# A change to a kernel

A Trainium2 kernel in Tile. Each change is traced through the code before it is run; then its result is given, and at the end why.

## The inputs

From the reference program:

~~~python
kernel_name = 'mk_xattn_ffn_d1_seqx_r2_b63e39'
~~~

The reference program's inputs, by name, type and shape:

~~~text
x: float32 [8, 1024, 1024]
ctx_2048: float32 [8, 64, 1024]
mask_BxS2_bk0: bool [8, 64]
L0_ffn_factors: float32 [8, 1024, 1024]
L0_ffn_bias: float32 [1024]
~~~

## The kernel

This version passes the check below.

~~~python
import math
from contextlib import ExitStack
import concourse.bass as bass
import concourse.tile as tile
from concourse import mybir
from concourse.bass import ts
from concourse.masks import make_identity
from concourse._compat import with_exitstack
F32 = mybir.dt.float32
AF = mybir.ActivationFunctionType
ALU = mybir.AluOpType
AX = mybir.AxisListType
EPS = 1e-5
NEG = 1e30
@with_exitstack
def kernel_body(
    ctx: ExitStack,
    tc: tile.TileContext,
    x: bass.AP,
    mem: bass.AP,
    mask: bass.AP,
    factors: bass.AP,
    bias: bass.AP,
    out: bass.AP,
):
    nc = tc.nc
    P = 128
    B, S, D = x.shape
    M = mem.shape[1]
    R = factors.shape[0]
    Q = 32
    NA = P // Q
    DA = D // NA
    NC = DA // Q
    KH = NC // 2
    H = D // 2
    G = 4 * P
    NG = B * S // G
    GPB = S // G
    ISR = 1.0 / math.sqrt(R)
    xf = x.flatten_outer_dims()
    of = out.flatten_outer_dims()
    ctx.enter_context(tc.manual_schedule())
    const = ctx.enter_context(tc.tile_pool(name="const", bufs=1))
    xpool = ctx.enter_context(tc.tile_pool(name="xpool", bufs=12))
    big = ctx.enter_context(tc.tile_pool(name="big", bufs=9))
    work = ctx.enter_context(tc.tile_pool(name="work", bufs=1))
    small = ctx.enter_context(tc.tile_pool(name="small", bufs=3))
    psum = ctx.enter_context(tc.tile_pool(name="psum", bufs=4, space=bass.MemoryType.PSUM))
    spare = []
    def bank(name: str, tag: str = "ps"):
        if tag == "ps" and spare:
            spare.append(spare.pop(0))
            tag = spare[0]
        return psum.tile([P, 512], F32, tag=tag, name=name, bufs=4 if tag == "ps" else 2)
    def big_tile(shape, name: str):
        return big.tile(shape, F32, tag="big", name=name)
    ident = const.tile([P, P], F32, name="ident")
    make_identity(nc, ident)
    neghalf = const.tile([P, 4], F32, name="neghalf")
    nc.gpsimd.memset(neghalf, -0.5)
    mask_raw = const.tile([P, B, M], mask.dtype, name="mask_raw")
    maskf = const.tile([P, B, M], F32, name="maskf")
    valid = const.tile([P, B], F32, name="valid")
    bias_bc = const.tile([P, D], F32, name="bias_bc")
    st = {}
    def load_memory(b: int, eng):
        m = work.tile([P, D], F32, tag="mem", name=f"mem_{b}")
        eng.dma_start(m[:M], mem[b])
        eng.dma_start(m[M:], mem[b])
        st["mem", b] = m
    def centre_memory(b: int, eng):
        m = st["mem", b]
        mc = xpool.tile([P, D], F32, tag="x", name=f"memc_{b}")
        msum = small.tile([P, 1], F32, tag="msum", name=f"msum_{b}")
        nc.scalar.activation(mc[:M], m[:M], AF.Copy, accum_out=msum[:M])
        mneg = small.tile([P, 1], F32, tag="mneg", name=f"mneg_{b}")
        nc.gpsimd.tensor_scalar_mul(mneg[:M], msum[:M], -1.0 / D)
        nc.scalar.activation(mc[:M], m[:M], AF.Identity, bias=mneg[:M])
        mb = work.tile([P, M // Q, DA], F32, tag="memb", name=f"memb_{b}")
        for a in range(NA):
            for g in range(M // Q):
                eng.dma_start(mb[ts(a, Q), g, :], mc[ts(g, Q), ts(a, DA)])
        st["memb", b] = mb
    def transpose_memory(b: int):
        mT = work.tile([P, NC, M], F32, tag="memT", name=f"memT_{b}")
        mb = st.pop(("memb", b)).rearrange("p g (i c) -> p g c i", i=Q)
        nc.vector.transpose(mT.rearrange("p c (g j) -> p g c j", j=Q), mb)
        st["memT", b] = mT
    def load_blocks(g: int, eng):
        for h in range(2):
            xb = big_tile([P, 8, DA], f"xb_{g}_{h}")
            t0 = g * G + h * 2 * P
            for a in range(NA):
                eng.dma_start(
                    xb[ts(a, Q)],
                    xf[t0 : t0 + 2 * P, ts(a, DA)].rearrange("(t j) d -> j t d", j=Q),
                )
            st["xb", g, h] = xb
    def load_rows(g: int, eng):
        for t in range(4):
            xt = xpool.tile([P, D], F32, tag="x", name=f"x_{g}_{t}")
            eng.dma_start(xt, xf[ts(4 * g + t, P), :])
            st["x", g, t] = xt
    def row_sums(g: int):
        s1 = small.tile([P, 4], F32, tag="s1", name=f"sum_{g}")
        junk = work.tile([P, D], F32, tag="junk", name=f"junk_{g}")
        for t in range(4):
            nc.scalar.activation(junk, st["x", g, t], AF.Copy, accum_out=s1[:, t : t + 1])
        nmean = small.tile([P, 4], F32, tag="nmean", name=f"nmean_{g}")
        nc.gpsimd.tensor_scalar_mul(nmean, s1, -1.0 / D)
        st["nmean", g] = nmean
    def row_squares(g: int):
        nmean = st.pop(("nmean", g))
        ss = small.tile([P, 4], F32, tag="ss", name=f"ss_{g}")
        junk = work.tile([P, D], F32, tag="junk", name=f"junk2_{g}")
        for t in range(4):
            nc.scalar.activation(
                junk, st["x", g, t], AF.Square, bias=nmean[:, t : t + 1], accum_out=ss[:, t : t + 1]
            )
        rs = small.tile([P, 4], F32, tag="rs", name=f"rs_{g}")
        nc.gpsimd.tensor_scalar_add(rs, ss, D * EPS)
        nc.gpsimd.tensor_tensor(rs, rs, neghalf, ALU.pow)
        st["rs", g] = rs
    def transpose_blocks(g: int, h: int):
        xb = st["xb", g, h]
        xT = big_tile([P, NC, 8 * Q], f"xT_{g}_{h}")
        nc.vector.transpose(
            xT.rearrange("p c (t j) -> p t c j", j=Q), xb.rearrange("p t (i c) -> p t c i", i=Q)
        )
        st["xb", g, h] = xT
    def scores(g: int):
        mT = st["memT", g // GPB]
        ps = bank(f"scT_{g}")
        for c in range(NC):
            for h in range(2):
                nc.tensor.matmul(
                    ps[ts(h, M), : 2 * P],
                    mT[:, c, :],
                    st["xb", g, h][:, c, :],
                    start=(c == 0),
                    stop=(c == NC - 1),
                )
        scT = work.tile([P, 2 * P], F32, tag="scT", name=f"scTs_{g}")
        nc.scalar.copy(scT, ps[:, : 2 * P])
        st.pop(("xb", g, 0)), st.pop(("xb", g, 1))
        st["scT", g] = scT
    def scores_back(g: int):
        scT = st.pop(("scT", g))
        ps = bank(f"sc_{g}")
        for q in range(2):
            nc.tensor.transpose(ps[:, ts(q, P)], scT[:, ts(q, P)], ident)
        st["sc", g] = ps
    def softmax(g: int):
        b = g // GPB
        sc = st.pop(("sc", g))[:, : 2 * P].rearrange("p (q h m) -> p q h m", q=2, h=2)
        rs = st.pop(("rs", g)).rearrange("p (h q) -> p q h", h=2)
        s = work.tile([P, 2, 2, M], F32, tag="sm", name=f"sm_{g}")
        nc.vector.tensor_tensor(
            s, sc, rs.unsqueeze(3).broadcast_to([P, 2, 2, M]), ALU.mult
        )
        s4 = s.rearrange("p q h m -> p (q h) m")
        nc.vector.tensor_tensor(
            s4, s4, maskf[:, b, :].unsqueeze(1).broadcast_to([P, 4, M]), ALU.add
        )
        nmax = small.tile([P, 4], F32, tag="nmax", name=f"nmax_{g}")
        nc.vector.tensor_reduce(nmax, s4, AX.X, ALU.max, negate=True)
        e = work.tile([P, 4, M], F32, tag="e", name=f"e_{g}")
        den = small.tile([P, 4], F32, tag="den", name=f"den_{g}")
        for k in range(4):
            nc.scalar.activation(
                e[:, k], s4[:, k], AF.Exp, bias=nmax[:, k : k + 1], accum_out=den[:, k : k + 1]
            )
        st["e", g], st["den", g] = e, den
    def weights_back(g: int):
        b = g // GPB
        e = st.pop(("e", g)).rearrange("p k m -> p (k m)")
        rden = small.tile([P, 4], F32, tag="rden", name=f"rden_{g}")
        nc.vector.reciprocal(rden, st.pop(("den", g)))
        st["rden", g] = rden
        ps = bank(f"eTp_{g}")
        for q in range(2):
            nc.tensor.transpose(ps[:, ts(q, P)], e[:, ts(q, P)], ident)
        eT = work.tile([P, 2, P], F32, tag="eT", name=f"eT_{g}")
        nc.scalar.mul(eT.rearrange("p q t -> p (q t)"), ps[:, : 2 * P], valid[:, b : b + 1])
        st["eT", g] = eT
    def read_out(g: int, q: int):
        m = st["mem", g // GPB]
        eT = st["eT", g]
        for n in range(2):
            for h in range(2):
                ps = bank(f"ro_{g}_{q}_{n}_{h}")
                nc.tensor.matmul(
                    ps, eT[ts(h, M), q, :], m[ts(h, M), ts(n, H)], start=True, stop=True
                )
                st["ro", g, q, n, h] = ps
    def residual(g: int, q: int):
        rden = st["rden", g]
        for n in range(2):
            for h in range(2):
                xt = st["x", g, 2 * h + q][:, ts(n, H)]
                k = 2 * q + h
                nc.vector.scalar_tensor_tensor(
                    xt, st.pop(("ro", g, q, n, h)), rden[:, k : k + 1], xt, ALU.mult, ALU.add
                )
    def norm_stats(g: int, q: int):
        mv = small.tile([P, 2, 2], F32, tag="mv", name=f"mv_{g}_{q}")
        for h in range(2):
            xt = st["x", g, 2 * h + q]
            stats = small.tile([P, 2, 6], F32, tag="stats", name=f"st_{g}_{q}_{h}")
            for n in range(2):
                nc.vector.bn_stats(stats[:, n, :], xt[:, ts(n, H)])
            nc.vector.bn_aggr(mv[:, h, :], stats)
        rstd = small.tile([P, 2], F32, tag="rstd", name=f"rstd_{g}_{q}")
        nc.gpsimd.tensor_scalar_add(rstd, mv[:, :, 1], EPS)
        nc.gpsimd.tensor_tensor(rstd, rstd, neghalf[:, :2], ALU.pow)
        nb = small.tile([P, 2], F32, tag="nb", name=f"nb_{g}_{q}")
        nc.gpsimd.tensor_tensor(nb, mv[:, :, 0], rstd, ALU.mult)
        nc.gpsimd.tensor_scalar_mul(nb, nb, -1.0)
        st["norm", g, q] = rstd, nb
    def normalize(g: int, q: int):
        rstd, nb = st.pop(("norm", g, q))
        h2 = big_tile([P, 2, D], f"h_{g}_{q}")
        for h in range(2):
            nc.scalar.activation(
                h2[:, h, :],
                st["x", g, 2 * h + q],
                AF.Identity,
                bias=nb[:, h : h + 1],
                scale=rstd[:, h : h + 1],
            )
        st["h", g, q] = h2
    def add_bias(g: int, q: int):
        for h in range(2):
            xt = st["x", g, 2 * h + q]
            nc.gpsimd.tensor_add(xt, xt, bias_bc)
    def relayout(g: int, q: int, eng):
        h2 = st.pop(("h", g, q))
        hb = big_tile([P, 2, 4, DA], f"hb_{g}_{q}")
        for t in range(4):
            for a in range(NA):
                eng.dma_start(hb[ts(a, Q), :, t, :], h2[ts(t, Q), :, ts(a, DA)])
        st["hb", g, q] = hb
    def transpose_rows(g: int, q: int):
        hb = st.pop(("hb", g, q))
        hT = big_tile([P, 2, NC, P], f"hT_{g}_{q}")
        for h in range(2):
            nc.vector.transpose(
                hT[:, h].rearrange("p c (t j) -> p t c j", j=Q),
                hb[:, h].rearrange("p t (i c) -> p t c i", i=Q),
            )
        st["hT", g, q] = hT
    def combine_rows(g: int, q: int, which=(1, 2, 4, 3)):
        hT = st["hT", g, q]
        a11, a12 = hT[:, 0, :KH], hT[:, 0, KH:]
        a21, a22 = hT[:, 1, :KH], hT[:, 1, KH:]
        if which[0] == 1:
            s1, s2, s4 = (
                work.tile([P, KH, P], F32, tag=f"s_{k}", name=f"s{k}_{g}_{q}") for k in (1, 2, 4)
            )
            st["ops", g, q] = {
                1: (a11, "b11"),
                5: (s1, "t1"),
                6: (s2, "t2"),
                3: (s4, "b22"),
                7: (a21, "t3"),
                2: (a12, "b21"),
                4: (a22, "t4"),
            }
            st["s", g, q] = s1, s2, s4
        s1, s2, s4 = st["s", g, q]
        for k in which:
            if k == 1:
                nc.vector.tensor_add(s1, a21, a22)
            if k == 2:
                nc.vector.tensor_sub(s2, s1, a11)
            if k == 4:
                nc.vector.tensor_sub(s4, a12, s2)
            if k == 3:
                nc.vector.tensor_sub(a21, a11, a21)
    wq = {}
    UNITS = [(1, "u", True), (5, "v", True), (6, "u", False), (3, "v", False),
             (7, "u", False), (2, "z", True), (4, "u", False)]
    GIVES = {1: (0, 0), 5: (1, 1), 6: (0, 1), 3: (0, 1), 7: (1, 1), 2: (0, 0), 4: (1, 0)}
    def product(g: int, q: int, u: int):
        p, key, first = UNITS[u]
        lhs, rhs = st["ops", g, q][p]
        if first:
            st["y", g, q, key] = bank(f"y{key}_{g}_{q}", "ps" if key == "z" else key)
        ps = st["y", g, q, key]
        for c in range(KH):
            nc.tensor.matmul(
                ps,
                lhs[:, c, :],
                wq[rhs][:, c, :],
                start=(first and c == 0),
                stop=(c == KH - 1),
                skip_group_check=True,
            )
    def give(g: int, q: int, u: int):
        p, key, _ = UNITS[u]
        h, n = GIVES[p]
        xt = st["x", g, 2 * h + q][:, ts(n, H)]
        nc.vector.scalar_tensor_tensor(xt, st["y", g, q, key], ISR, xt, ALU.mult, ALU.add)
    def store(g: int, q: int, eng):
        for h in range(2):
            t = 2 * h + q
            eng.dma_start(of[ts(4 * g + t, P), :], st.pop(("x", g, t)))
    for key in ("b11", "t2", "b22", "b21", "t1", "t3", "t4"):
        wq[key] = const.tile([P, KH, H], F32, name=key)
    QUADS = [("b11", "t2"), ("b21", "b22")]
    NS = NC // 2
    def load_factor(step: int, r: int):
        f = big_tile([P, 2, D], f"f_{step}_{r}")
        nc.sync.dma_start(
            f, factors[r].rearrange("(p c) e -> p c e", c=NC)[:, 2 * step : 2 * step + 2, :]
        )
        return f
    def sum_on_pe(f, first: bool, last: bool, banks):
        for c in range(2):
            for n in range(2):
                nc.tensor.matmul(banks[c, n], ident, f[:, c, ts(n, H)], start=first, stop=last)
    def combine_factors(step: int):
        c = slice(2 * (step % 2), 2 * (step % 2) + 2)
        w = {key: tile[:, c, :] for key, tile in wq.items()}
        if step < 2:
            nc.vector.tensor_sub(w["t1"], w["t2"], w["b11"])
        else:
            nc.vector.tensor_sub(w["t3"], w["b22"], wq["t2"][:, c, :])
            nc.vector.tensor_sub(w["t2"], w["b22"], w["t1"])
            nc.vector.tensor_sub(w["t4"], w["b21"], w["t2"])
    nc.scalar.dma_start(
        mask_raw.rearrange("p b m -> p (b m)"),
        mask.rearrange("b m -> (b m)").partition_broadcast(P),
    )
    load_memory(0, nc.scalar)
    load_blocks(0, nc.sync)
    load_rows(0, nc.scalar)
    nc.scalar.dma_start(bias_bc, bias.partition_broadcast(P))
    nc.vector.tensor_copy(maskf, mask_raw)
    nc.vector.tensor_reduce(valid, maskf, AX.X, ALU.max)
    nc.vector.tensor_scalar(maskf, maskf, NEG, -NEG, ALU.mult, ALU.add)
    done = set()
    def unit(g: int, q: int, u: int):
        product(g, q, u)
        give(g, q, u)
        done.add((g, q, u))
    def beside(i: int, s: int):
        if (i, s) == (0, 0):
            centre_memory(0, nc.scalar)
            row_sums(0)
            transpose_blocks(0, 0)
            transpose_blocks(0, 1)
        if (i, s) == (0, 1):
            transpose_memory(0)
            row_squares(0)
        if (i, s) == (0, 2):
            scores(0)
        if (i, s) == (0, 3):
            scores_back(0)
            softmax(0)
        if (i, s) == (1, 0):
            weights_back(0)
            read_out(0, 0)
            residual(0, 0)
        if (i, s) == (1, 1):
            norm_stats(0, 0)
            read_out(0, 1)
            normalize(0, 0)
            relayout(0, 0, nc.sync)
            residual(0, 1)
        if (i, s) == (1, 2):
            norm_stats(0, 1)
            normalize(0, 1)
            add_bias(0, 0)
            relayout(0, 1, nc.scalar)
        if (i, s) == (1, 3):
            transpose_rows(0, 0)
            add_bias(0, 1)
        if (i, s) == (2, 0):
            combine_rows(0, 0)
            unit(0, 0, 0)
            transpose_rows(0, 1)
        if (i, s) == (2, 1):
            unit(0, 0, 1)
        if (i, s) == (2, 2):
            combine_rows(0, 1, (1,))
            unit(0, 1, 0)
            load_blocks(1, nc.sync)
        if (i, s) == (2, 3):
            unit(0, 1, 1)
            load_rows(1, nc.scalar)
        if (i, s) == (3, 1):
            transpose_blocks(1, 0)
            row_sums(1)
        if (i, s) == (3, 2):
            transpose_blocks(1, 1)
            row_squares(1)
    for step in range(NS):
        left, right = (wq[key][:, 2 * (step % 2) : 2 * (step % 2) + 2, :] for key in QUADS[step // 2])
        sums = {(c, n): bank(f"sum_{step}_{c}_{n}") for c in range(2) for n in range(2)}
        first = None
        for s in range(4):
            f = load_factor(step, s)
            fp = load_factor(step, 4 + s)
            sum_on_pe(fp, s == 0, s == 3, sums)
            if s == 0:
                first = f
            else:
                for n, w in enumerate((left, right)):
                    nc.vector.tensor_add(w, (first if s == 1 else f)[:, :, ts(n, H)], f[:, :, ts(n, H)] if s == 1 else w)
            spare[:] = ["u", "v"]
            beside(step, s)
            spare.clear()
        for n, w in enumerate((left, right)):
            for c in range(2):
                nc.vector.tensor_add(w[:, c, :], sums[c, n], w[:, c, :])
        combine_factors(step)
    for g in range(NG):
        n, m = g + 1, g + 2
        more, most = n < NG, m < NG
        bn = n // GPB
        if g > 0:
            store(g - 1, 1, nc.sync)
        if most:
            load_blocks(m, nc.sync)
            load_rows(m, nc.sync)
        for k in range(14):
            q, u = divmod(k, 7)
            if (g, q, u) not in done:
                product(g, q, u)
            if k == 0:
                if g > 0:
                    combine_rows(g, 0, (4, 3))
                if more:
                    scores(n)
            if k == 1:
                if g > 0:
                    transpose_rows(g, 1)
                if more:
                    scores_back(n)
            if k == 2 and more:
                softmax(n)
            if k == 3:
                if more:
                    weights_back(n)
                if g > 0:
                    combine_rows(g, 1, (1, 2))
            if k == 4:
                if more:
                    read_out(n, 0)
                if most:
                    row_sums(m)
                combine_rows(g, 1, (4, 3) if g > 0 else (2, 4, 3))
                if g > 0:
                    add_bias(g, 1)
            if k == 5 and more:
                residual(n, 0)
            if k == 6 and more:
                norm_stats(n, 0)
                read_out(n, 1)
            if k == 7:
                store(g, 0, nc.sync)
                if more:
                    normalize(n, 0)
                    relayout(n, 0, nc.sync)
                    residual(n, 1)
                if m % GPB == 0 and most:
                    load_memory(m // GPB, nc.sync)
            if k == 8 and more:
                norm_stats(n, 1)
                add_bias(n, 0)
                normalize(n, 1)
                relayout(n, 1, nc.sync)
            if k == 9 and most:
                transpose_blocks(m, 0)
                row_squares(m)
                if m % GPB == 0:
                    centre_memory(m // GPB, nc.sync)
            if k == 10 and most:
                transpose_blocks(m, 1)
            if k == 12 and more:
                transpose_rows(n, 0)
            if k == 13:
                if more:
                    combine_rows(n, 0, (1, 2))
                if most and m % GPB == 0:
                    transpose_memory(m // GPB)
            if (g, q, u) not in done:
                give(g, q, u)
    store(NG - 1, 1, nc.sync)
_INS = ["x", "ctx_2048", "mask_BxS2_bk0", "L0_ffn_factors", "L0_ffn_bias"]
_OUTS = [((8, 1024, 1024), "float32")]
def kernel(**inputs):
    import numpy as _np
    import concourse.bacc as _bacc
    import concourse.tile as _tile
    from concourse import mybir as _mybir
    from concourse.bass_utils import run_bass_kernel_spmd as _run
    nc = _bacc.Bacc("TRN2", target_bir_lowering=False, num_devices=1)
    arrays, args = {}, []
    for name in _INS:
        a = _np.ascontiguousarray(inputs[name])
        arrays[f"in_{name}_dram"] = a
        args.append(nc.dram_tensor(f"in_{name}_dram", a.shape, _mybir.dt.from_np(a.dtype), kind="ExternalInput").ap())
    for i, (shape, dtype) in enumerate(_OUTS):
        dt = _mybir.dt.from_np(_np.dtype(dtype))
        args.append(nc.dram_tensor(f"out_{i}_dram", shape, dt, kind="ExternalOutput").ap())
    with _tile.TileContext(nc) as tc:
        kernel_body(tc, *args)
    r = _run(nc, [arrays], core_ids=[0])
    got = tuple(r.results[0][f"out_{i}_dram"] for i in range(len(_OUTS)))
    return got[0]
~~~

## The check

Each version is built for the chip and then run in the instruction-level simulator with its race detector on. The run must end, and the outputs must be finite and agree with the reference within bounds. A version can fail by a data race, a semaphore race, a deadlock, NaN or inf, wrong values, a read of memory that it has not written, or a refusal by the build. The simulator fills memory that was never written with NaN and refuses most reads of bytes that still belong to an earlier tile. Tile gives a tile its slot at its first write; tiles of one tag take their slots in the order in which the code first writes them, while other ready work may be reordered; a deadlock over slots is found when the kernel is built.

## Change 1, to the kernel above

~~~diff
--- before.py
+++ after.py
@@ -46,13 +46,14 @@
     big = ctx.enter_context(tc.tile_pool(name="big", bufs=9))
     work = ctx.enter_context(tc.tile_pool(name="work", bufs=1))
     small = ctx.enter_context(tc.tile_pool(name="small", bufs=3))
-    psum = ctx.enter_context(tc.tile_pool(name="psum", bufs=4, space=bass.MemoryType.PSUM))
-    spare = []
-    def bank(name: str, tag: str = "ps"):
-        if tag == "ps" and spare:
-            spare.append(spare.pop(0))
-            tag = spare[0]
-        return psum.tile([P, 512], F32, tag=tag, name=name, bufs=4 if tag == "ps" else 2)
+    psum = ctx.enter_context(tc.tile_pool(name="psum", bufs=1, space=bass.MemoryType.PSUM))
+    COMMON = ["ps0", "ps1", "ps2", "ps3"]
+    ring = list(COMMON)
+    def bank(name: str, tag: str = ""):
+        if not tag:
+            ring.append(ring.pop(0))
+            tag = ring[-1]
+        return psum.tile([P, 512], F32, tag=tag, name=name)
     def big_tile(shape, name: str):
         return big.tile(shape, F32, tag="big", name=name)
     ident = const.tile([P, P], F32, name="ident")
@@ -69,7 +70,7 @@
         eng.dma_start(m[:M], mem[b])
         eng.dma_start(m[M:], mem[b])
         st["mem", b] = m
-    def centre_memory(b: int, eng):
+    def centre_memory(b: int):
         m = st["mem", b]
         mc = xpool.tile([P, D], F32, tag="x", name=f"memc_{b}")
         msum = small.tile([P, 1], F32, tag="msum", name=f"msum_{b}")
@@ -77,15 +78,14 @@
         mneg = small.tile([P, 1], F32, tag="mneg", name=f"mneg_{b}")
         nc.gpsimd.tensor_scalar_mul(mneg[:M], msum[:M], -1.0 / D)
         nc.scalar.activation(mc[:M], m[:M], AF.Identity, bias=mneg[:M])
-        mb = work.tile([P, M // Q, DA], F32, tag="memb", name=f"memb_{b}")
-        for a in range(NA):
-            for g in range(M // Q):
-                eng.dma_start(mb[ts(a, Q), g, :], mc[ts(g, Q), ts(a, DA)])
-        st["memb", b] = mb
+        st["memc", b] = mc
     def transpose_memory(b: int):
+        mc = st.pop(("memc", b))
+        ps = bank(f"memTp_{b}")
+        for c in range(NC):
+            nc.tensor.transpose(ps[:, ts(c, M)], mc[:M, c::NC], ident[:M, :M])
         mT = work.tile([P, NC, M], F32, tag="memT", name=f"memT_{b}")
-        mb = st.pop(("memb", b)).rearrange("p g (i c) -> p g c i", i=Q)
-        nc.vector.transpose(mT.rearrange("p c (g j) -> p g c j", j=Q), mb)
+        nc.scalar.copy(mT.rearrange("p c m -> p (c m)"), ps)
         st["memT", b] = mT
     def load_blocks(g: int, eng):
         for h in range(2):
@@ -129,6 +129,26 @@
             xT.rearrange("p c (t j) -> p t c j", j=Q), xb.rearrange("p t (i c) -> p t c i", i=Q)
         )
         st["xb", g, h] = xT
+    def transpose_rows_pe(src, n: int, banks_of: int, put):
+        for c0 in range(0, NC, banks_of):
+            ps = bank("tp")
+            for c in range(banks_of):
+                for t in range(n):
+                    nc.tensor.transpose(ps[:, ts(c * n + t, P)], src[t][:, c0 + c :: NC], ident)
+            nc.scalar.copy(put(c0), ps)
+    def transpose_x_pe(g: int, h: int):
+        xT = big_tile([P, NC, 2 * P], f"xT_{g}_{h}")
+        flat = xT.rearrange("p c t -> p (c t)")
+        rows = [st["x", g, 2 * h + t] for t in range(2)]
+        transpose_rows_pe(rows, 2, 2, lambda c0: flat[:, c0 * 2 * P : (c0 + 2) * 2 * P])
+        st["xb", g, h] = xT
+    def transpose_h_pe(g: int, q: int):
+        h2 = st.pop(("h", g, q))
+        hT = big_tile([P, 2, NC, P], f"hT_{g}_{q}")
+        for h in range(2):
+            flat = hT[:, h].rearrange("p c t -> p (c t)")
+            transpose_rows_pe([h2[:, h]], 1, 4, lambda c0: flat[:, c0 * P : (c0 + 4) * P])
+        st["hT", g, q] = hT
     def scores(g: int):
         mT = st["memT", g // GPB]
         ps = bank(f"scT_{g}")
@@ -218,13 +238,17 @@
         nc.gpsimd.tensor_tensor(nb, mv[:, :, 0], rstd, ALU.mult)
         nc.gpsimd.tensor_scalar_mul(nb, nb, -1.0)
         st["norm", g, q] = rstd, nb
-    def normalize(g: int, q: int):
+    def normalize(g: int, q: int, chunks: bool = True):
         rstd, nb = st.pop(("norm", g, q))
         h2 = big_tile([P, 2, D], f"h_{g}_{q}")
         for h in range(2):
+            src, dst = st["x", g, 2 * h + q], h2[:, h, :]
+            if chunks:
+                src = src.rearrange("p (a i c) -> p a c i", a=NA, c=NC)
+                dst = dst.rearrange("p (a c i) -> p a c i", a=NA, c=NC)
             nc.scalar.activation(
-                h2[:, h, :],
-                st["x", g, 2 * h + q],
+                dst,
+                src,
                 AF.Identity,
                 bias=nb[:, h : h + 1],
                 scale=rstd[:, h : h + 1],
@@ -247,7 +271,7 @@
         for h in range(2):
             nc.vector.transpose(
                 hT[:, h].rearrange("p c (t j) -> p t c j", j=Q),
-                hb[:, h].rearrange("p t (i c) -> p t c i", i=Q),
+                hb[:, h].rearrange("p t (c i) -> p t c i", i=Q),
             )
         st["hT", g, q] = hT
     def combine_rows(g: int, q: int, which=(1, 2, 4, 3)):
@@ -286,7 +310,7 @@
         p, key, first = UNITS[u]
         lhs, rhs = st["ops", g, q][p]
         if first:
-            st["y", g, q, key] = bank(f"y{key}_{g}_{q}", "ps" if key == "z" else key)
+            st["y", g, q, key] = bank(f"y{key}_{g}_{q}", "" if key == "z" else f"{key}{q}")
         ps = st["y", g, q, key]
         for c in range(KH):
             nc.tensor.matmul(
@@ -334,9 +358,7 @@
         mask.rearrange("b m -> (b m)").partition_broadcast(P),
     )
     load_memory(0, nc.scalar)
-    load_blocks(0, nc.sync)
-    load_rows(0, nc.scalar)
-    nc.scalar.dma_start(bias_bc, bias.partition_broadcast(P))
+    load_rows(0, nc.sync)
     nc.vector.tensor_copy(maskf, mask_raw)
     nc.vector.tensor_reduce(valid, maskf, AX.X, ALU.max)
     nc.vector.tensor_scalar(maskf, maskf, NEG, -NEG, ALU.mult, ALU.add)
@@ -346,80 +368,97 @@
         give(g, q, u)
         done.add((g, q, u))
     def beside(i: int, s: int):
+        if (i, s) == (0, -1):
+            centre_memory(0)
+            transpose_memory(0)
+            transpose_x_pe(0, 0)
+            transpose_x_pe(0, 1)
+            scores(0)
+            row_sums(0)
+            row_squares(0)
         if (i, s) == (0, 0):
-            centre_memory(0, nc.scalar)
-            row_sums(0)
-            transpose_blocks(0, 0)
-            transpose_blocks(0, 1)
+            scores_back(0)
         if (i, s) == (0, 1):
-            transpose_memory(0)
-            row_squares(0)
+            softmax(0)
+            nc.scalar.dma_start(bias_bc, bias.partition_broadcast(P))
         if (i, s) == (0, 2):
-            scores(0)
-        if (i, s) == (0, 3):
-            scores_back(0)
-            softmax(0)
-        if (i, s) == (1, 0):
             weights_back(0)
             read_out(0, 0)
             residual(0, 0)
-        if (i, s) == (1, 1):
+        if (i, s) == (0, 3):
             norm_stats(0, 0)
             read_out(0, 1)
-            normalize(0, 0)
-            relayout(0, 0, nc.sync)
             residual(0, 1)
+        if (i, s) == (1, 0):
+            normalize(0, 0, False)
+            norm_stats(0, 1)
+            transpose_h_pe(0, 0)
+        if (i, s) == (1, 1):
+            add_bias(0, 0)
+            normalize(0, 1, False)
+            transpose_h_pe(0, 1)
         if (i, s) == (1, 2):
-            norm_stats(0, 1)
-            normalize(0, 1)
-            add_bias(0, 0)
-            relayout(0, 1, nc.scalar)
+            combine_rows(0, 0)
+            load_rows(1, nc.sync)
         if (i, s) == (1, 3):
-            transpose_rows(0, 0)
             add_bias(0, 1)
         if (i, s) == (2, 0):
-            combine_rows(0, 0)
             unit(0, 0, 0)
-            transpose_rows(0, 1)
+            unit(0, 0, 1)
         if (i, s) == (2, 1):
-            unit(0, 0, 1)
+            combine_rows(0, 1, (1,))
+            transpose_x_pe(1, 0)
         if (i, s) == (2, 2):
-            combine_rows(0, 1, (1,))
+            transpose_x_pe(1, 1)
+            row_sums(1)
+        if (i, s) == (2, 3):
+            scores(1)
+            row_squares(1)
+        if (i, s) == (3, 0):
+            scores_back(1)
+            softmax(1)
+        if (i, s) == (3, 1):
+            weights_back(1)
+            read_out(1, 0)
+            residual(1, 0)
+        if (i, s) == (3, 2):
+            norm_stats(1, 0)
+            read_out(1, 1)
+            normalize(1, 0)
+            relayout(1, 0, nc.scalar)
+            residual(1, 1)
+        if (i, s) == (3, 3):
+            norm_stats(1, 1)
+            normalize(1, 1)
+            relayout(1, 1, nc.scalar)
             unit(0, 1, 0)
-            load_blocks(1, nc.sync)
-        if (i, s) == (2, 3):
             unit(0, 1, 1)
-            load_rows(1, nc.scalar)
-        if (i, s) == (3, 1):
-            transpose_blocks(1, 0)
-            row_sums(1)
-        if (i, s) == (3, 2):
-            transpose_blocks(1, 1)
-            row_squares(1)
     for step in range(NS):
-        left, right = (wq[key][:, 2 * (step % 2) : 2 * (step % 2) + 2, :] for key in QUADS[step // 2])
-        sums = {(c, n): bank(f"sum_{step}_{c}_{n}") for c in range(2) for n in range(2)}
-        first = None
+        c2 = slice(2 * (step % 2), 2 * (step % 2) + 2)
+        w2 = [wq[key][:, c2, :] for key in QUADS[step // 2]]
+        sums = {(c, n): bank(f"sum_{step}_{c}_{n}", COMMON[2 * c + n]) for c in range(2) for n in range(2)}
+        ring[:] = ["u0", "v0", "u1", "v1"] if step < 2 else ["u1", "v1"]
+        beside(step, -1)
+        before = None
         for s in range(4):
             f = load_factor(step, s)
             fp = load_factor(step, 4 + s)
             sum_on_pe(fp, s == 0, s == 3, sums)
-            if s == 0:
-                first = f
-            else:
-                for n, w in enumerate((left, right)):
-                    nc.vector.tensor_add(w, (first if s == 1 else f)[:, :, ts(n, H)], f[:, :, ts(n, H)] if s == 1 else w)
-            spare[:] = ["u", "v"]
+            if s > 0:
+                for n, w in enumerate(w2):
+                    nc.vector.tensor_add(w, w if before is None else before[:, :, ts(n, H)], f[:, :, ts(n, H)])
+            before = f if s == 0 else None
             beside(step, s)
-            spare.clear()
-        for n, w in enumerate((left, right)):
+        for n, w in enumerate(w2):
             for c in range(2):
                 nc.vector.tensor_add(w[:, c, :], sums[c, n], w[:, c, :])
         combine_factors(step)
+    ring[:] = COMMON
     for g in range(NG):
         n, m = g + 1, g + 2
         more, most = n < NG, m < NG
-        bn = n // GPB
+        attend = more and n > 1
+        fresh = most and m % GPB == 0
         if g > 0:
             store(g - 1, 1, nc.sync)
         if most:
@@ -432,60 +471,61 @@
             if k == 0:
                 if g > 0:
                     combine_rows(g, 0, (4, 3))
-                if more:
+                if attend:
                     scores(n)
             if k == 1:
                 if g > 0:
                     transpose_rows(g, 1)
-                if more:
+                if attend:
                     scores_back(n)
-            if k == 2 and more:
+            if k == 2 and attend:
                 softmax(n)
             if k == 3:
-                if more:
+                if attend:
                     weights_back(n)
                 if g > 0:
                     combine_rows(g, 1, (1, 2))
             if k == 4:
-                if more:
+                if attend:
                     read_out(n, 0)
                 if most:
                     row_sums(m)
                 combine_rows(g, 1, (4, 3) if g > 0 else (2, 4, 3))
                 if g > 0:
                     add_bias(g, 1)
-            if k == 5 and more:
+            if k == 5 and attend:
                 residual(n, 0)
-            if k == 6 and more:
+            if k == 6 and attend:
                 norm_stats(n, 0)
                 read_out(n, 1)
             if k == 7:
+                if fresh:
+                    load_memory(m // GPB, nc.sync)
                 store(g, 0, nc.sync)
-                if more:
+                if attend:
                     normalize(n, 0)
                     relayout(n, 0, nc.sync)
                     residual(n, 1)
-                if m % GPB == 0 and most:
-                    load_memory(m // GPB, nc.sync)
             if k == 8 and more:
-                norm_stats(n, 1)
+                if attend:
+                    norm_stats(n, 1)
                 add_bias(n, 0)
-                normalize(n, 1)
-                relayout(n, 1, nc.sync)
+                if attend:
+                    normalize(n, 1)
+                    relayout(n, 1, nc.sync)
             if k == 9 and most:
                 transpose_blocks(m, 0)
+                if fresh:
+                    centre_memory(m // GPB)
                 row_squares(m)
-                if m % GPB == 0:
-                    centre_memory(m // GPB, nc.sync)
             if k == 10 and most:
                 transpose_blocks(m, 1)
+            if k == 11 and fresh:
+                transpose_memory(m // GPB)
             if k == 12 and more:
                 transpose_rows(n, 0)
-            if k == 13:
-                if more:
-                    combine_rows(n, 0, (1, 2))
-                if most and m % GPB == 0:
-                    transpose_memory(m // GPB)
+            if k == 13 and more:
+                combine_rows(n, 0, (1, 2))
             if (g, q, u) not in done:
                 give(g, q, u)
     store(NG - 1, 1, nc.sync)
~~~

### Trace

**Step 1, the hunks in order.**
- PSUM pool: tag "ps" (4 bufs) and tags "u", "v" (2 each) become eight one-slot tags: ps0..ps3, u0, v0, u1, v1. `bank` rotates a list `ring`.
- `centre_memory` keeps `mc` (tag "x"). `transpose_memory` does 8 PE transposes into one bank and a ScalarE copy into `memT`. Tag memb goes.
- New `transpose_rows_pe`, `transpose_x_pe`, `transpose_h_pe`, with big tiles xT and hT.
- `normalize` gains `chunks`, and `transpose_rows` reads `(c i)` instead of `(i c)`.
- `product` uses tag `{key}{q}`, or the ring for "z".
- Prologue: group 0's block loads go, and `bias_bc` is loaded at (0,1).
- `beside` is rescheduled. All of group 0's and group 1's attention moves before the main loop.
- The factor loop uses fixed sum banks, a ring per step, and `before`.
- Main loop: `attend` guards n=1. The memory load, centring and transposition move to k=7, 9 and 11.

**Step 2, sizes.** D=1024, so NC=8, DA=256, KH=4, H=512. With B=8, S=1024, G=512, there are NG=16 groups and GPB=2. `ps[ts(h, M)]` for h=0,1 together with `m[M:]` give M=64. PSUM: eight tags × one 2 KiB bank = 8 banks, exactly the capacity. SBUF loses memb and gains no tag.

**Step 3, does the PE layout equal the old one?** The old 32×32 route puts feature d = a·256+i·8+c at partition a·32+i, chunk c, so d = 8p+c. The new slice `src[t][:, c0 + c :: NC]` has 128 columns, with column p being 8p+c. These are equal. For x: `ts(c * n + t, P)` with n=2 puts (c,t) at c·256+t·128. `flat[:, c0 * 2 * P : (c0 + 2) * 2 * P]` is 512 wide with the same inner order. Trips c0=0,2,4,6 cover columns 0..2047. For h: n=1, four chunks, c0=0 and 4, 512 columns each. Memory: input [64,128], identity [64,64], output [128,64] at `ts(c, 64)`. c=7 ends at 512, inside the bank. Row tiles 2h+t match the old `t0 = g*G + h*2*P`.

**Step 4, chunked normalize.** Source `(a i c)->a c i` and destination `(a c i)` store each 256-wide slice c-major. The relayout copies slices whole, and `(c i) -> p t c i` reads them back. Group 0 uses `False` with `transpose_h_pe`, which needs natural order. Groups 1 and up use the default with `transpose_rows`. No group mixes the two: `transpose_rows(g, 1)` runs only for g>0, and `transpose_rows(n, 0)` starts at n=1.

**Step 5, PSUM in steps 0 and 1.** Ring u0,v0,u1,v1. memTp u0; xT_0_0 v0,u1,v1,u0; xT_0_1 the same; scT v0; sc u1, read by `softmax(0)` at (0,1). eTp v1; the four read-outs u0,v0,u1,v1, consumed by `residual`. Sum banks are apart, on ps0..3. A transpose may clear written-bits of its whole bank, but no open group sits in a ring bank here.

**Step 6, steps 2 and 3.** `unit(0,0,0)` and `unit(0,0,1)` open u0 and v0, whose contents must survive into the main loop. The ring is then `["u1", "v1"]`, so no ring tile lands there. In step 3: sc u1, eTp v1, then `read_out(1, 0)` asks for u1,v1,u1,v1 before `residual(1, 0)` is written. Is that a deadlock? PE's third matmul waits for residual 0 on VectorE. Residual 0 waits only for PE's first matmul, `rden` and `x`. VectorE's earlier work (factor adds for s=1, softmax, reciprocal) needs nothing from PE after that matmul. Residual 2 then waits for matmul 3. The chain advances alternately. The passing kernel relies on the same kind of wait: at k=5 its "z" bank is a fifth "ps" tile ahead of the residual. At (3,2) VectorE has `norm_stats(1, 0)` and then `residual(1, 1)`, again with no backward edge. `unit(0,1,0)` and `unit(0,1,1)` take u1 and v1 only at (3,3), after those releases, and no ring request follows before `ring[:] = COMMON`.

**Step 7, steady ring.** For g≥1: scT ps(j), sc j+1, eTp j+2, ro j+3..j+6, z j+7 (same bank as the first ro), ro ×4, possibly memTp, z. z at k=5 waits for residual(n,0) op 0. VectorE before it has combine k4 and give k4, fed by PE work already issued. The last read-out at k=6 waits for give k5, earlier on VectorE. memTp at k=11 waits for residual(n,1) at k=7. None of these closes a loop. Tag u1 at k=7 waits for give of the previous group's unit 6, long done.

**Step 8, big slots (9).** Step 0: xT ×2 are released by `scores(0)`, then the factors. Step 1: hT00, h01, hT01 and up to three factors: 6. Step 2: hT ×2, xT ×2, factors ≤3: 7. Step 3: hT ×2, hb10, h11, hb11 and f, fp: 7. g=0 k=9: hT01, hb10, hb11, xb ×2, xT20: 6. Steady k=8: hT, xb ×2, h ×2, hb ×2: 7. All fit.

**Step 9, x slots (12).** Group 0 has 4, memc_0 is a fifth, and group 1 makes 8. g=0 loads group 2: 12. memc_1 at k=9 needs `store(0, 0)` at k=7, which frees two. `load_rows(3)` comes after `store(0, 1)`, and memc_1's last read is at k=11.

**Step 10, mem and memT with one slot.** `load_memory(1)` at g=0: the last reader is read_out(1,1) at (3,2). g=2, k=7: `load_memory(2)` follows read_out(3,1) at k=6, so the slot of tag `mem` is reused only after that use. memT_2 at k=11 follows scores(3) at k=0. `centre_memory` at k=9 precedes the transposition.

**Step 11, factors and combinations.** s=1: w = before + f. s=2,3: `before` is None, so w += f. That is four factors plus four on PE. Units 0 and 1 use b11 and t1, complete after step 1, whereas t2 is rewritten only in steps 2 and 3. s_1 of (0,1) is written at (2,1), after unit(0,0,1). s_2 and s_4 of (0,1) are written at k=4, after products k=2 and k=3.

**Step 12, bias and residual order.** `bias_bc` is issued at (0,1), first read at (1,1). `add_bias(0,q)` follows `normalize(0,q)`. add_bias(1,0) runs at g=0 k=8 outside `attend`; add_bias(1,1) runs at g=1 k=4. Each is applied once. Statistics for group 1 are popped once, and row sums resume at m=2.

**Step 13, operands.** PE transposes write fp32 PSUM from fp32 SBUF, and ScalarE reads PSUM. GpSimd touches no PSUM. The ScalarE pattern [128,4,8,32] is partition plus three dims.

**Step 14, weighing.** No fault was followed to a failure. The riskiest new access is the four read-outs over two one-slot banks at (3,1). It is closed by `residual` reading in the same n,h order on an engine that waits for no later PE work. The forecast is that the version passes; the residual risk is a slot deadlock there.

Verdict before the run: it passes the check (chance of passing: 86 in 100).

### Result

The version passed the check. It also gave the right result on a Trainium2 chip.

## Why change 1 passed

A near version deadlocked:

~~~text
DeadlockException: Deadlock detected!
Tile s1_0_1_451 (needed by I-454, InstTensorTensor from kernel.py::298) is waiting for a slot of tag 's_1' of pool 'work' (bufs=1); all of that tag's slots are held by s1_0_0_424.
Tile sum_2_0_0_460 (needed by I-468, InstMatmult from kernel.py::346) is waiting for a slot of tag 'ps0' of pool 'psum' (bufs=1); all of that tag's slots are held by sum_1_0_0_319.
If the tiles on a line above must be live at the same time, raise bufs= for their tag or give some of them another tag.
  line 549, in kernel: with _tile.TileContext(nc) as tc:
~~~

From that version to this one:

~~~diff
--- before.py
+++ after.py
@@ -403,9 +403,9 @@
         if (i, s) == (1, 3):
             add_bias(0, 1)
-            combine_rows(0, 1, (1,))
         if (i, s) == (2, 0):
             unit(0, 0, 0)
             unit(0, 0, 1)
         if (i, s) == (2, 1):
+            combine_rows(0, 1, (1,))
             transpose_x_pe(1, 0)
         if (i, s) == (2, 2):
~~~

The order that could most easily break is the reuse of the one-slot tag `s_1`. `s1_0_0` is last read by `unit(0, 0, 1)`, because `UNITS[1]` takes operand 5, `(s1, "t1")`. `combine_rows(0, 1, (1,))` then writes `s1_0_1` with VectorE.

The near version wrote it at (1,3), before step 1's closing `nc.vector.tensor_add(w[:, c, :], sums[c, n], w[:, c, :])`. That add is queued behind the waiting write, and it must read `sum_1_0_0` before `ps0` is free. On TensorE, step 2's first `sum_on_pe` needs `ps0` for `sum_2_0_0` and stands ahead of `unit(0, 0, 1)`, which would release `s1_0_0`. This closes the cycle. The message names both held slots, `s_1` by `s1_0_0_424` and `ps0` by `sum_1_0_0_319`; the queue edges between them come from the code.

Here the combine is at (2,1). Step 1's closing adds and both units of (2,0) are already written, so neither queue waits for its own later work. The deciding rule is from message and code: a write waits for its tag's slot, so under `manual_schedule` that slot's last reader must not stand behind work that waits for what is queued behind that write on the writing queue. The Trainium skill's page "PSUM — Partial Sum Buffer" says VectorE's queue is strict FIFO and matmuls complete in program order.

The trace in hindsight. The forecast was right. Step 11 holds the deciding fact, "written at (2,1), after unit(0,0,1)", but it treats this as a data order and never links it to the `ps0` sum banks. Step 14 instead names the read-outs over two banks as the riskiest access, so the real margin was only partly seen. The pass settles steps 6 to 9: alternating `u1` and `v1` in `read_out(1, 0)`, the rotation in the main loop, nine big slots and twelve x slots all build without deadlock. No step rested on left-out lines.

To carry over. When prologue work is moved between steps that reuse one-slot tags, check for each write that the last reader of its slot on the other engine is not queued behind a PSUM bank which the writing engine frees only after that write.
